# A change to a kernel

A Trainium2 kernel in raw Bass. Each change is traced through the code before it is run; then its result is given, and at the end why.

## The inputs

From the reference program:

~~~python
kernel_name = 'mk_adaln_d4_jaxref_r8_b0dc43'
~~~

The reference program's inputs, by name, type and shape:

~~~text
L0_attn_x: float32 [16, 256, 128]
L0_attn_w_qkv: float32 [128, 384]
L0_attn_w_out: float32 [128, 128]
L0_attn_bandha_gate: float32 [16, 8]
L0_ffn_gate_w: float32 [64, 128]
L0_ffn_gate_bias: float32 [64]
L0_ffn_w_gate: float32 [64, 128, 64]
L0_ffn_w_up: float32 [64, 128, 64]
L0_ffn_w_down: float32 [64, 64, 128]
L0_c: float32 [16, 128]
L0_wmod: float32 [128, 768]
L1_attn_Wq: float32 [128, 256]
L1_attn_Wk: float32 [128, 256]
L1_attn_Wv: float32 [128, 256]
L1_attn_Wo: float32 [256, 128]
L1_attn_lambda_q1: float32 [16, 8]
L1_attn_lambda_k1: float32 [16, 8]
L1_attn_lambda_q2: float32 [16, 8]
L1_attn_lambda_k2: float32 [16, 8]
L1_attn_rms_scale: float32 [16]
L1_ffn_Wfc_s: float32 [128, 512]
L1_ffn_bfc_s: float32 [512]
L1_ffn_Wproj_s: float32 [512, 128]
L1_ffn_bproj_s: float32 [128]
L1_ffn_Wr: float32 [128, 8]
L1_ffn_Wfc: float32 [8, 128, 512]
L1_ffn_bfc: float32 [8, 512]
L1_ffn_Wproj: float32 [8, 512, 128]
L1_ffn_bproj: float32 [8, 128]
L1_c: float32 [16, 128]
L1_wmod: float32 [128, 768]
L2_attn_Wq: float32 [128, 128]
L2_attn_bq: float32 [128]
L2_attn_Wk: float32 [8, 128]
L2_attn_Wv: float32 [8, 128]
L2_attn_bv: float32 [8]
L2_attn_Wo: float32 [128, 128]
L2_attn_bo: float32 [128]
L2_ffn_g1: float32 [128]
L2_ffn_g2: float32 [128]
L2_ffn_wq: float32 [128, 128]
L2_ffn_wk: float32 [128, 32]
L2_ffn_wv: float32 [128, 32]
L2_ffn_wo: float32 [128, 128]
L2_ffn_gate: float32 [128, 4]
L2_ffn_w1: float32 [4, 128, 384]
L2_ffn_w2: float32 [4, 384, 128]
L2_ffn_w3: float32 [4, 128, 384]
L2_c: float32 [16, 128]
L2_wmod: float32 [128, 768]
L3_attn_ln1_w: float32 [128]
L3_attn_ln1_b: float32 [128]
L3_attn_wq: float32 [128, 128]
L3_attn_bq: float32 [128]
L3_attn_wk: float32 [128, 128]
L3_attn_bk: float32 [128]
L3_attn_wv: float32 [128, 128]
L3_attn_bv: float32 [128]
L3_attn_wo: float32 [128, 128]
L3_attn_bo: float32 [128]
L3_attn_ln2_w: float32 [128]
L3_attn_ln2_b: float32 [128]
L3_attn_fc_w: float32 [128, 512]
L3_attn_fc_b: float32 [512]
L3_attn_proj_w: float32 [512, 128]
L3_attn_proj_b: float32 [128]
L3_ffn_w_router: float32 [8, 128]
L3_ffn_w1: float32 [8, 128, 176]
L3_ffn_w2: float32 [8, 176, 128]
L3_ffn_w3: float32 [8, 128, 176]
L3_c: float32 [16, 128]
L3_wmod: float32 [128, 768]
~~~

## The kernel

This version passes the check below. Parts that the changes do not touch are left out, as marked.

~~~python
from contextlib import ExitStack
import numpy as np
import concourse.bass as bass
from concourse import mybir
P = 128
F32 = mybir.dt.float32
BF16 = mybir.dt.bfloat16
ALU = mybir.AluOpType
ACT = mybir.ActivationFunctionType
AX = mybir.AxisListType.X
NB, T, D = 16, 256, 128
NTOK = NB * T
HD = 8
NEG = -1.0e30
# ... lines 15 to 18 left out
C_ID, C_MEAN, C_TRI, C_COS, C_SIN = 0, 128, 256, 384, 640
# ... lines 20 to 37 left out
    up, lo = np.array([2.0 ** 36, 2.0 ** -17, 0.0]), np.array([0.0, -2.0 ** -16, -2.0 ** 37])
    k[MAX0 - 32:MAX0 - 30] = 1.0
    for tile, row in ((0, 50 - 32), (1, 57 - 32)):
        for n in range(4):
            q[row + n, tile], k[row + n, tile] = i // 27 == n, -2.0 ** 64 * (i // 27 > n)
    row = FREE - 32
# ... lines 44 to 48 left out
def bits16(a):
    u = np.ascontiguousarray(a, np.float32).view(np.uint32)
    u = ((u + 0x7FFF + ((u >> 16) & 1)) >> 16).astype(np.uint16)
    return np.ascontiguousarray(u).view(np.float32)
class Chip:
    def __init__(self, nc, ctx, ins):
        self.nc, self.ctx, self.ins = nc, ctx, ins
        self.sems, self.free = {}, []
        self.XT = self.sb("XT", [P, NTOK])
        self.HT = self.sb("HT", [P, NTOK])
        self.CST = self.sb("CST", [P, C_END])
        self.MOD = self.sb("MOD", [P, 4, 6, NB])
# ... lines 61 to 63 left out
        self.bank = [ctx.enter_context(nc.psum_tensor(f"bank{i}", [P, 512], F32)) for i in range(8)]
        self.ID = self.CST[:, C_ID:C_ID + P]
        self.MEAN = self.CST[:, C_MEAN:C_MEAN + P]
    def sb(self, name, shape, dt=F32, ctx=None):
        return (ctx or self.ctx).enter_context(self.nc.sbuf_tensor(name, shape, dt))
    def sem(self, name):
        if name not in self.sems:
            self.sems[name] = self.ctx.enter_context(self.nc.semaphore(name))
        return self.sems[name]
def start_phase(c, x_in):
    nc, b = c.nc, c.bank
    G = 4
# ... lines 76 to 80 left out
        SG = c.sb("SGm", [P, 4, 2, NB], ctx=ctx)
# ... lines 82 to 86 left out
        x_turned, x_copied = c.sem("x_turned"), c.sem("x_copied")
        xv = x_in.rearrange("b (g p) d -> p (b g) d", p=P)
        block = ctx.enter_context(nc.Block())
        @block.sync
        def _(sp):
            sp.dma_start(c.CST[:, :], c.ins["consts"]).then_inc(const_in, 16)
            for g in range(NG):
                sp.dma_start(XS[:, g, :, :], xv[:, g * G:(g + 1) * G, :]).then_inc(x_landed[g], 16)
        @block.scalar
        def _(act):
            for l in range(4):
                act.dma_start(CT[:, l, :], c.ins[f"cT{l}"]).then_inc(mod_in, 16)
                act.dma_start(WM[:, l, :], c.ins[f"wmod{l}"]).then_inc(mod_in, 16)
            act.wait_ge(mod_in, 16 * 8)
            nc.scalar.activation(SC[:, :, :], CT[:, :, :], ACT.Silu).then_inc(silu_ready, 1)
        @block.gpsimd
        def _(pool):
            nc.gpsimd.memset(c.HALF[:, :], -0.5).then_inc(const_ready, 1)
            nc.gpsimd.memset(c.ONES[:, :], 1.0).then_inc(const_ready, 1)
        @block.tensor
        def _(pe):
            pe.wait_ge(const_in, 16)
            for g in range(NG):
                pe.wait_ge(x_landed[g], 16)
                if g >= 2:
                    pe.wait_ge(x_copied, g - 1)
                for k in range(G):
                    m = pe.transpose(b[g % 2][:, k * P:(k + 1) * P], XS[:, g, k, :], c.ID)
                m.then_inc(x_turned, 1)
            pe.wait_ge(silu_ready, 1)
            for l in range(4):
                for j in range(6):
                    m = pe.matmul(b[2][:, (l * 6 + j) * NB:(l * 6 + j + 1) * NB],
                                  WM[:, l, j * D:(j + 1) * D], SC[:, l, :], start=True, stop=True)
            m.then_inc(mod_mm, 1)
# ... lines 122 to 143 left out
    G = 4
# ... lines 145 to 149 left out
        block = ctx.enter_context(nc.Block())
        @block.tensor
        def _(pe):
            for g in range(NG):
                if g >= 2:
                    pe.wait_ge(o_copied, g - 1)
                for k in range(G):
                    t = g * G + k
                    m = pe.transpose(b[g % 2][:, k * P:(k + 1) * P], c.XT[:, t * P:(t + 1) * P], c.ID)
                m.then_inc(o_turned, 1)
        @block.vector
        def _(v):
            for g in range(NG):
                v.wait_ge(o_turned, g + 1)
                v.tensor_copy(XS[:, g, :, :].rearrange("p k d -> p (k d)"), b[g % 2][:, :]).then_inc(o_copied, 1)
        @block.sync
        def _(sp):
            for g in range(NG):
                sp.wait_ge(o_copied, g + 1)
                sp.dma_start(ov[:, g * G:(g + 1) * G, :], XS[:, g, :, :]).then_inc(o_out, 16)
            sp.wait_ge(o_out, 16 * NG)
class Signal:
    def __init__(self, sem):
        self.sem, self.base, self.per = sem, 0, 1
    def value(self, b, k=None):
        return b * self.per + (self.base + (self.per if k is None else k))
def after(eng, signal, b, k=None):
    value = signal.value(b, k)
    if not isinstance(value, int) or value > 0:
        eng.wait_ge(signal.sem, value)
def signals(c, **per):
    found = []
    for name, n in per.items():
        s = c.free.pop() if c.free else Signal(c.sem(name))
        s.per = n
        found.append(s)
    return found
def close(c, found, n=NB):
    for s in found:
        s.base += n * s.per
    c.free.extend(reversed(found))
def attention_phase(c, cfg):
    nc, bank = c.nc, c.bank
# ... lines 193 to 206 left out
    R2 = cfg["CW"] // P
# ... lines 208 to 216 left out
    with ExitStack() as ctx:
        sb = lambda name, shape, dt=F32: c.sb(cfg["name"] + name, shape, dt, ctx)
# ... lines 219 to 224 left out
        VE, RS, DG = sb("VE", [P, 2]), sb("RS", [P, 2]), sb("DG", [P, 2, P])
# ... lines 226 to 230 left out
        M2 = sb("M2", [HG, 2, 2, T], BF16)
# ... lines 232 to 246 left out
            HM, OH, SG, SGM, GATE = sb("HM", [P, P]), sb("OH", [P, T]), sb("SG", [P, 1]), sb("SGM", [P, P]), sb("GATE", [P, T])
        if diff:
            CX2 = sb("CX2", [P, 2, 4, VW])
            LQ = sb("LQ", [P, 4, 16, HD])
            LS, LE, NLAM = sb("LS", [P, 2, 16]), sb("LE", [P, 2, 16]), sb("NLAM", [P, 16])
            CSQ = sb("CSQ", [P, 2, 16, VW])
            CM, CR = sb("CM", [P, 2, 16]), sb("CR", [P, 2, 16])
        w_in, zeroed, vx_ones, sg_ready, sgm_ready, gate_mm, gate_ready, ls_ready, le_ready, lam_ready = (
            c.sem(cfg["name"][0:2] + n) if n in ("w_in", "zeroed", "vx_ones") else c.sem(n)
            for n in ("w_in", "zeroed", "vx_ones", "sg_ready", "sgm_ready", "gate_mm", "gate_ready",
                      "ls_ready", "le_ready", "lam_ready"))
        rows_in, rows_ready = c.sem(cfg["name"][0:2] + "rows_in"), c.sem(cfg["name"][0:2] + "rows_ready")
        S = signals(c, mean_ready=int(centered), xc_ready=int(centered), sq_ready=1, var_ready=1, ve_ready=1, rs_ready=1, dg_ready=1, bc_ready=1,
                    xn_ready=1, h_ready=1, qk_ready=QK, qk_copied=QK, half_ready=int(bool(rope)), rope_ready=int(bool(rope)),
                    hi_ready=R, res_ready=R, mid_ready=R, lo_ready=R, parts_sent=16 * 14, parts_sent_1=16 * 12 * (R - 1),
                    v_ready=1, v_copied=1, s_ready=NH, s_used=NH, nmq_ready=4 * int(causal), mt_ready=2, mhi_ready=2, mlo_ready=2, m_sent_0=16 * 2, m_sent_1=16 * 2,
                    st_ready=NH, p_ready=NH, pv_done=NU, ct_ready=NS, t_ready=NS, rc_ready=NS, cx_ready=NS,
                    dif_ready=2 * NS * DF, csq_ready=DF, cm_ready=2 * DF, cr_ready=DF, cxn_ready=DF,
# ... lines 265 to 290 left out
        tok = lambda b: slice(b * T, (b + 1) * T) if isinstance(b, int) else bass.ds(b * T, T)
        one = lambda b: slice(b, b + 1) if isinstance(b, int) else bass.ds(b, 1)
# ... lines 293 to 326 left out
        block = ctx.enter_context(nc.Block())
# ... lines 328 to 766 left out
def tok(b, n=T):
    return slice(b * n, (b + 1) * n) if isinstance(b, int) else bass.ds(b * n, n)
def one(b):
    return slice(b, b + 1) if isinstance(b, int) else bass.ds(b, 1)
def norm_phase(c, cfg, NT, LG=None, prefetch=()):
    nc, bank, SRC, centered = c.nc, c.bank, cfg["nsrc"], cfg["ncentered"]
    E = cfg.get("E", 0) if LG is not None else 0
    with ExitStack() as ctx:
        sb = lambda name, shape, dt=F32: c.sb(cfg["name"] + "n" + name, shape, dt, ctx)
        XC, SQ, XN = sb("XC", [P, 4, T]), sb("SQ", [P, 2, T]), sb("XN", [P, T])
        H = sb("H", [P, 4, T])
        VE, RS, DG = sb("VE", [P, 2, 2]), sb("RS", [P, 2, 2]), sb("DG", [P, 2, 2, P])
        COL, WR = sb("COL", [P, 2]), sb("WR", [P, max(E, 1)])
        S = signals(c, n_mean=int(centered), n_xc=int(centered), n_sq=1, n_var=1, n_ve=1, n_rs=1, n_dg=1, n_bc=1, n_xn=1,
                    n_h=1, n_copied=1, n_logits=int(E > 0), n_lg=int(E > 0))
        mean, xc, sq, var, ve, rs, dg, bc, xn, hr, copied, logits, lg = S
        w_in = c.sem(cfg["name"] + "n_w_in")
# ... lines 784 to 794 left out
        block = ctx.enter_context(nc.Block())
        @block.sync
        def _(sp):
            for dst, src in loads:
                sp.dma_start(dst, c.ins[src]).then_inc(w_in, 16)
            for dst, src, sem in prefetch:
                sp.dma_start(dst, c.ins[src]).then_inc(sem, 16)
# ... lines 802 to 833 left out
        def _(pool):
            def step(t, m):
                if has(-1, t):
                    d = (m - 1) % 2
                    after(pool, ve, t - 1)
                    after(pool, dg, t - 3)
                    nc.gpsimd.tensor_tensor(RS[:, d, :], VE[:, d, :], c.HALF[:, 0:2], ALU.pow).then_inc(rs.sem, 1)
            steps(pool, step)
        @block.scalar
        def _(act):
            def step(t, m):
                if has(0, t):
                    if centered:
                        after(act, xc, t)
                    after(act, var, t - 2)
                    nc.scalar.activation(SQ[:, m % 2, :], XC[:, m, :] if centered else SRC[:, tok(t)], ACT.Square).then_inc(sq.sem, 1)
                if has(-4, t):
                    after(act, hr, t - 4)
                    nc.scalar.copy(NT[:, tok(t - 4)], H[:, m % 4, :]).then_inc(copied.sem, 1)
            steps(act, step)
# ... lines 854 to 898 left out
NT_TILES = NTOK // P
def combine_phase(c, cfg, LG, CB3, CBF):
    nc, bank, E, name = c.nc, c.bank, cfg["E"], cfg["name"]
    N = NT_TILES
    G = 8
    with ExitStack() as ctx:
        sb = lambda nm, shape, dt=F32: c.sb(name + "c" + nm, shape, dt, ctx)
        PB, W = sb("PB", [P, N, E]), sb("W", [P, N, E])
        R1, R2, R3, R4 = (sb(f"R{k}", [P, N]) for k in range(4))
        GG = G if E == 64 else E
        KEY = sb("KEY", [P, N, GG])
        RK, SELG, CMP = sb("RK", [P, N, GG]), sb("SELG", [P, N, GG]), sb("CMP", [P, N, GG, GG])
        EP = min(E, 32)
# ... lines 912 to 915 left out
            SFC, BIAS, M8 = sb("SFC", [P, N, E]), sb("BIAS", [P, E]), sb("M8", [P, N, 8])
            T1, SEL = sb("T1", [P, N, E]), sb("SEL", [P, N, E])
            M1, M2, CNT, GB = (sb(nm, [P, N, 8]) for nm in ("M1", "M2", "CNT", "GB"))
            RUN = sb("RUN", [P, N, E])
        r_in, r_act, r_step, r_run, r_pos, r_val, r_t, r_hi, r_res, r_mid, r_lo, r_z, r_tm = (
            c.sem("r_" + nm) for nm in ("in", "act", "step", "run", "pos", "val", "t", "hi", "res", "mid", "lo", "z", "tm"))
        base = c.counts
        b0 = dict(base)
        block = ctx.enter_context(nc.Block())
        bc3 = lambda a, n: a.unsqueeze(2).to_broadcast([P, N, n])
        loads = [(BIAS[:, :], "rbias")] if E == 64 else []
        @block.sync
        def _(sp):
            for dst, src in loads:
                sp.dma_start(dst, c.ins[src]).then_inc(r_in, 16)
        @block.gpsimd
        def _(pool):
            nc.gpsimd.memset(CB3[:, :, :], 0.0).then_inc(r_z, 1)
# ... lines 934 to 978 left out
        def _(v):
            count = [b0["step"]]
            def then(ins):
                count[0] += 1
                ins.then_inc(r_step, 1)
                v.wait_ge(r_step, count[0])
# ... lines 985 to 994 left out
            if E == 64:
                v.wait_ge(r_act, b0["act"] + 1)
                g4 = lambda a: a.rearrange("p n (g k) -> p (n g) k", g=8)
                gb = lambda a: a.rearrange("p n g -> p (n g)").unsqueeze(2).to_broadcast([P, N * 8, 8])
                sfc = g4(SFC[:, :, :])
# ... lines 1000 to 1034 left out
                    last = v.scalar_tensor_tensor(w, bank[q][:, :], cfg["CAP"] - 0.5, w, ALU.is_lt, ALU.mult)
# ... lines 1036 to 1069 left out
def experts_phase(c, cfg, NT, W1, W3, W2, CB3, CBF, w_in, nw):
    nc, bank, name = c.nc, c.bank, cfg["name"]
    NCH, sel, glu, fn = cfg["NCH"], cfg["sel"], cfg["glu"], cfg["fn"]
    F = 512
    NI = NTOK // F
    new = [s is not None and (m == 0 or sel[m - 1] != s) for m, s in enumerate(sel)]
    NBC = sum(new)
    kth = [sum(new[:m + 1]) - 1 for m in range(NCH)]
    gated = [s is not None for s in sel]
    NGT = sum(gated)
# ... lines 1080 to 1083 left out
    with ExitStack() as ctx:
        sb = lambda nm, shape, dt=F32: c.sb(name + "e" + nm, shape, dt, ctx)
        SG, HS, T1 = sb("SG", [P, 2, F]), sb("HS", [P, 4, F]), sb("T1", [P, F])
# ... lines 1087 to 1094 left out
        S = signals(c, e_g=NCH, e_u=NCH * int(glu), e_act=NCH, e_bc=NBC, e_t1=NCH * int(glu), e_hs=NGT, e_dn=NCH,
# ... lines 1096 to 1108 left out
        block = ctx.enter_context(nc.Block())
        @block.sync
        def _(sp):
            for dst, src in small:
                sp.dma_start(dst, c.ins[src]).then_inc(s_in, 16)
        @block.gpsimd
        def _(pool):
            if NBC:
                nc.gpsimd.dma_start(SELB[:, :, :].rearrange("p k x -> p (k x)"), c.ins[cfg["selector"]]).then_inc(sel_in, 16)
        @block.tensor
        def _(pe):
# ... lines 1120 to 1123 left out
            def up(i, j, m):
# ... lines 1125 to 1140 left out
            def down(i, j, m):
                if gated[m]:
                    after(pe, hs_ready, i, gi[m] + 1)
                else:
                    after(pe, act_done, i, m + 1)
                if m == 0:
                    after(pe, y_used, i - 2)
                mm = pe.matmul(bank[6 + j][:, :], W2[:, m, :], HS[:, m % 4, :], start=(m == 0), stop=(m == NCH - 1 and CBF is None))
                mm.then_inc(dn_done.sem, 1)
                if m == NCH - 1 and CBF is not None:
                    pe.matmul(bank[6 + j][:, :], BPJ[:, :], CBF[:, tok(i, F)], start=False, stop=True).then_inc(y_ready.sem, 1)
# ... lines 1152 to 1162 left out
        def _(act):
            act.wait_ge(s_in, 16 * len(small))
            def step(i, j):
                for m in range(NCH):
                    q = (j * NCH + m) % 2
                    after(act, g_ready, i, m + 1)
                    if glu:
                        after(act, t1_ready, i, m - 1)
                    elif gated[m]:
                        after(act, hs_ready, i - 1 if m == 0 else i, gi[(m - 1) % NCH])
                    if not gated[m]:
                        slot_used(act, i, m)
                    dst = HS[:, m % 4, :] if not gated[m] else SG[:, q, :]
                    nc.scalar.activation(dst, bank[q][:, :], fn, bias=FB[:, m:m + 1] if cfg.get("hbias") else 0.0)\
                        .then_inc(act_done.sem, 1)
            steps(act, step)
        @block.vector
        def _(v):
# ... lines 1181 to 1217 left out
def linear_attention_phase(c, NT):
    nc, bank = c.nc, c.bank
    N = NT_TILES
    with ExitStack() as ctx:
        sb = lambda nm, shape, dt=F32: c.sb("l" + nm, shape, dt, ctx)
        WQKV, BIAS, WO, BO = sb("WQKV", [P, 384]), sb("BIAS", [1, 384]), sb("WO", [P, P]), sb("BO", [P, 1])
        X, V, RL, EX, FQK = sb("X", [P, 2, P]), sb("V", [P, 2, P]), sb("RL", [P, 256]), sb("EX", [P, 256]), sb("F", [P, 2, 256])
        M1, M2 = sb("M1", [P, 2, 8, 8, 16]), sb("M2", [P, 16, 8, 8])
        KV, KS, NUM, DQ = sb("KV", [P, 8, 8]), sb("KS", [P, 8]), sb("NUM", [P, 16, 8]), sb("DQ", [P, 16, 8])
        DN, RD, AT, ATT = sb("DN", [P, 16]), sb("RD", [P, 16]), sb("AT", [P, 2, P]), sb("ATT", [P, P])
        w_in = c.sem("l_w_in")
        S = signals(c, l_x=1, l_p=1, l_v=1, l_rl=1, l_ex=1, l_f=1, l_m1=1, l_kv=1, l_ks=1, l_m2=1, l_num=1,
                    l_dq=1, l_dn=2, l_rd=1, l_at=1, l_t=1, l_att=1, l_o=1, l_y=1)
        xr, pr, vr, rl, ex, fr, m1, kv, ks, m2, num, dq, dn, rd, at, tr, att, orr, yr = S
# ... lines 1232 to 1241 left out
        block = ctx.enter_context(nc.Block())
        @block.sync
        def _(sp):
            for dst, src in loads:
                sp.dma_start(dst, c.ins[src]).then_inc(w_in, 16)
        @block.scalar
        def _(act):
            def step(t, p):
                if has(1, t):
# ... lines 1251 to 1256 left out
                    nc.scalar.copy(V[:, 1 - p, :], bank[1 - p][:, 256:384]).then_inc(vr.sem, 1)
                if has(-1, t):
                    after(act, tr, t - 1)
                    after(act, orr, t - 2)
                    nc.scalar.copy(ATT[:, :], bank[2][:, 0:P]).then_inc(att.sem, 1)
                if has(2, t):
                    b, j = t + 2, p
                    after(act, pr, b - 2)
                    nc.scalar.copy(X[:, j, :], NT[:, tok(b, P)]).then_inc(xr.sem, 1)
            steps(act, step)
        @block.tensor
        def _(pe):
            pe.wait_ge(w_in, 16 * len(loads))
            def step(t, p):
                if has(-1, t):
# ... lines 1272 to 1274 left out
                    pe.transpose(bank[2][:, 0:P], AT[:, j, :], c.ID).then_inc(tr.sem, 1)
# ... lines 1276 to 1286 left out
        def _(pool):
            def step(t, p):
                if has(1, t):
                    b, j = t + 1, 1 - p
                    fk = FQK[:, j, P:2 * P].rearrange("p (h d) -> p d h", d=8).unsqueeze(2).to_broadcast([P, 8, 8, 16])
                    vv = V[:, j, :].rearrange("p (h e) -> p e h", e=8).unsqueeze(1).to_broadcast([P, 8, 8, 16])
                    after(pool, vr, b)
                    after(pool, fr, b)
                    after(pool, kv, b - 2)
                    nc.gpsimd.tensor_tensor(M1[:, j, :, :, :], fk, vv, ALU.mult).then_inc(m1.sem, 1)
            steps(pool, step)
        @block.vector
        def _(v):
            v.wait_ge(w_in, 16 * len(loads))
            def step(t, p):
                if has(1, t):
# ... lines 1303 to 1306 left out
                    v.scalar_tensor_tensor(FQK[:, j, :], EX[:, :], 1.0, RL[:, :], ALU.min, ALU.add).then_inc(fr.sem, 1)
                if has(0, t):
                    after(v, m1, t)
                    after(v, m2, t - 1)
                    v.tensor_reduce(KV[:, :, :], M1[:, p, :, :, :], AX, ALU.add).then_inc(kv.sem, 1)
                    after(v, dq, t - 1)
                    v.tensor_reduce(KS[:, :], FQK[:, p, P:2 * P].rearrange("p (h d) -> p d h", d=8), AX, ALU.add).then_inc(ks.sem, 1)
                if has(0, t):
# ... lines 1315 to 1317 left out
                    v.tensor_tensor(DQ[:, :, :], FQK[:, p, 0:P].rearrange("p (h d) -> p h d", d=8),
                                    KS[:, :].unsqueeze(1).to_broadcast([P, 16, 8]), ALU.mult).then_inc(dq.sem, 1)
                    after(v, kv, t)
                    after(v, num, t - 1)
                    v.tensor_tensor(M2[:, :, :, :], fq, kve, ALU.mult).then_inc(m2.sem, 1)
                    after(v, dq, t)
                    v.tensor_reduce(DN[:, :], DQ[:, :, :], AX, ALU.add).then_inc(dn.sem, 1)
                    after(v, m2, t)
                    v.tensor_reduce(NUM[:, :, :], M2[:, :, :, :], AX, ALU.add).then_inc(num.sem, 1)
                    after(v, dn, t, 1)
                    v.tensor_scalar(DN[:, :], DN[:, :], 1e-6, None, ALU.add).then_inc(dn.sem, 1)
                    after(v, dn, t)
                    v.reciprocal(RD[:, :], DN[:, :]).then_inc(rd.sem, 1)
# ... lines 1331 to 1335 left out
                if has(0, t):
# ... lines 1337 to 1339 left out
                    v.tensor_tensor(AT[:, p, :].rearrange("p (h e) -> p h e", h=16), NUM[:, :, :],
                                    RD[:, :].unsqueeze(2).to_broadcast([P, 16, 8]), ALU.mult).then_inc(at.sem, 1)
            steps(v, step)
    close(c, S, N)
def ffn(c, cfg):
    with ExitStack() as ctx:
        sb = lambda nm, shape, dt=F32: c.sb(cfg["name"] + nm, shape, dt, ctx)
        NCH, E = cfg["NCH"], cfg.get("E")
        NT = sb("NT", [P, NTOK])
        W1, W2 = sb("W1", [P, NCH * P]), sb("W2", [P, NCH, P])
        W3 = sb("W3", [P, NCH * P]) if cfg["glu"] else None
        w_in = c.sem(cfg["name"] + "w_in")
        loads = [(W1[:, :], cfg["w1"], w_in), (W2[:, :, :].rearrange("p m d -> p (m d)"), cfg["w2"], w_in)]
        if cfg["glu"]:
            loads.append((W3[:, :], cfg["w3"], w_in))
        CB3 = sb("CB3", [P, 2 if E == 64 else 1, NTOK], BF16) if E else None
        CBF = sb("CBF", [8, NTOK]) if cfg.get("ebias") else None
        with ExitStack() as inner:
            LG = c.sb(cfg["name"] + "LG", [P, NT_TILES, E], F32, inner) if E else None
            norm_phase(c, cfg, NT, LG, loads)
# ... lines 1360 to 1365 stand in the diff
        c = Chip(nc, ctx, ins)
        nc.disable_value_cache = True
        start_phase(c, ins["x"])
        ln = dict(centered=True, eps=1e-5)
        xnorm = dict(nsrc=c.XT, ncentered=True, neps=1e-5)
        hnorm = dict(nsrc=c.HT, ncentered=True, neps=1e-5)
# ... lines 1372 to 1379 stand in the diff
                    sel=[m // 4 for m in range(32)] + [None] * 4, glu=False, fn=ACT.Gelu_apprx_tanh,
                    w1="w1_1", w2="w2_1", selector="sel1", hbias="hb1", ybias="yb1", ebias="eb1"))
        attention_phase(c, dict(ln, name="a2", score_slots=8, layer=2, NH=16, HK=1, HV=1, VW=8, CW=128, causal=False,
                                bq="bq2", bv="bv2", bo="bo2", wq="wq2", wk="wk2", wv="wv2", wo="wo2", src=c.XT, dst=c.XT))
        norm_phase(c, dict(xnorm, name="h2", layer=2, nmod=3), c.HT)
        attention_phase(c, dict(name="a4", score_slots=8, layer=2, centered=False, eps=rms["neps"], NH=16, HK=16, HV=4, VW=8, CW=128,
                                causal=True, rope=True, plain=True, gain="g1", wq="wq4", wk="wk4", wv="wv4", wo="wo4",
                                src=c.HT, dst=c.HT))
        ffn(c, dict(rms, name="f2", layer=2, gmod=5, ngain="g2", wr="wr2", E=4, renorm=True, NCH=12,
                    sel=[m // 3 for m in range(12)], glu=True, fn=ACT.Silu, w1="w1_2", w3="w3_2", w2="w2_2",
                    selector="sel2", plus=True))
        norm_phase(c, dict(xnorm, name="h3", layer=3, nmod=0), c.HT)
        with ExitStack() as part:
            NT = c.sb("NT3", [P, NTOK], F32, part)
            norm_phase(c, dict(hnorm, name="i3", ngain="ln1w", nshift="ln1b"), NT)
            linear_attention_phase(c, NT)
        ffn(c, dict(hnorm, name="f4", layer=3, gmod=2, ngain="ln2w", nshift="ln2b", NCH=4, sel=[None] * 4, glu=False,
                    fn=ACT.Gelu, w1="w1_4", w2="w2_4", hbias="hb4", ybias="yb4", plus=True))
        ffn(c, dict(xnorm, name="f3", layer=3, nmod=3, gmod=5, wr="wr3", E=8, renorm=False, NCH=11,
                    sel=list(range(11)), glu=True, fn=ACT.Silu, w1="w1_3", w3="w3_3", w2="w2_3", selector="sel3"))
        end_phase(c, out)
def layout(x):
# ... lines 1402 to 1431 left out
    swap = lambda w: w.reshape(D, -1, 2, HD // 2)[:, :, ::-1].reshape(w.shape)
    wq, wk = x["L2_ffn_wq"], np.repeat(x["L2_ffn_wk"].reshape(D, 4, HD), 4, axis=1).reshape(D, -1)
    i["wq4"] = f(np.concatenate([heads(wq, 16), heads(swap(wq), 16)], 1))
    i["wk4"] = f(np.concatenate([heads(wk, 16), heads(swap(wk), 16)], 1))
    i["wv4"], i["wo4"], i["g1"], i["g2"] = f(np.repeat(x["L2_ffn_wv"].reshape(D, 4, 1, HD), 2, axis=2).reshape(D, -1)), f(x["L2_ffn_wo"]), col(x["L2_ffn_g1"]), col(x["L2_ffn_g2"])
    i["wqkv3"] = f(np.concatenate([x[f"L3_attn_w{k}"] for k in "qkv"], 1))
    i["bqkv3"] = f(np.concatenate([x[f"L3_attn_b{k}"] for k in "qkv"]).reshape(1, -1))
    i["wo3"], i["bo3"] = f(x["L3_attn_wo"]), col(x["L3_attn_bo"])
    for n in ("ln1", "ln2"):
        i[n + "w"], i[n + "b"] = col(x[f"L3_attn_{n}_w"]), col(x[f"L3_attn_{n}_b"])
# ... lines 1442 to 1448 stand in the diff
    i["hb1"] = f(np.concatenate([chunks(x["L1_ffn_bfc"]), chunks(x["L1_ffn_bfc_s"])], 1))
    i["wr1"], i["yb1"], i["eb1"] = f(x["L1_ffn_Wr"]), col(x["L1_ffn_bproj_s"]), f(x["L1_ffn_bproj"])
    i["w1_2"], i["w3_2"], i["w2_2"], i["wr2"] = up(x["L2_ffn_w1"]), up(x["L2_ffn_w3"]), down(x["L2_ffn_w2"]), f(x["L2_ffn_gate"])
# ... lines 1452 to 1459 stand in the diff
        for p in range(P):
            s[(m * P + p) // width % 32:P:32, m, p] = 1.0
    return s.reshape(P, -1)
def kernel(**inputs):
    import concourse.bacc as _bacc
    from concourse.bass_utils import run_bass_kernel_spmd as _run
    nc = _bacc.Bacc("TRN2", target_bir_lowering=False, num_devices=1)
    arrays = layout(inputs)
    ins = {n: nc.dram_tensor(f"in_{n}", a.shape, mybir.dt.from_np(a.dtype), kind="ExternalInput").ap()
# ... lines 1469 to 1473 left out
~~~

## The check

Each version is built for the chip and then run in the instruction-level simulator with its race detector on. The run must end, and the outputs must be finite and agree with the reference within bounds. A version can fail by a data race, a semaphore race, a deadlock, NaN or inf, wrong values, a read of memory that it has not written, or a refusal by the build. The simulator fills memory that was never written with NaN and refuses most reads of bytes that still belong to an earlier tile.

## Change 1, to the kernel above

~~~diff
--- before.py
+++ after.py
@@ -1360,6 +1360,342 @@
             if E:
                 combine_phase(c, cfg, LG, CB3, CBF)
         experts_phase(c, cfg, NT, W1, W3, W2, CB3, CBF, w_in, len(loads))
+def sparse_ffn(c, cfg):
+    nc, bank = c.nc, c.bank
+    E, N, CAP = 64, NT_TILES, cfg["CAP"]
+    G, NQ = 8, 16
+    ROW, DUMMY = D + E, P
+    NC4 = N // 4
+    with ExitStack() as outer:
+        ob = lambda nm, shape, dt=F32: c.sb("s" + nm, shape, dt, outer)
+        W13, W2 = ob("W13", [P, E, P]), ob("W2", [P, E // 2, P])
+        IDX = ob("IDX", [P, E], mybir.dt.int32)
+        w_in = c.sem("s_w_in")
+        XW = nc.dram_tensor("rows_and_weights", (DUMMY + NTOK, ROW), F32, kind="Internal").ap()
+        ACC = [nc.dram_tensor(f"sums{a}", (DUMMY + NTOK, D), F32, kind="Internal").ap() for a in range(2)]
+        NT = c.HT
+        with ExitStack() as ctx:
+            sb = lambda nm, shape, dt=F32: c.sb("r" + nm, shape, dt, ctx)
+            LG = sb("LG", [P, N, E])
+            norm_phase(c, cfg, NT, LG, [(W13[:, :, :].rearrange("p e x -> p (e x)"), "w13_0", w_in),
+                                        (W2[:, :, :].rearrange("p e x -> p (e x)"), cfg["w2"], w_in)])
+            XTM, ZT = sb("XTM", [P, N, ROW]), sb("ZT", [P, D])
+            PB, SFC, T1 = sb("PB", [P, N, E]), sb("SFC", [P, N, E]), sb("T1", [P, N, E])
+            BIAS, M8 = sb("BIAS", [P, E]), sb("M8", [P, N, 8])
+            M1, M2, CNT, GB, KEY, RK, SELG = (sb(nm, [P, N, 8]) for nm in ("M1", "M2", "CNT", "GB", "KEY", "RK", "SELG"))
+            CMP = sb("CMP", [P, N, G, G])
+            R1, R2 = sb("R1", [P, N]), sb("R2", [P, N])
+            SEL, RUN = sb("SEL", [P, N, E], BF16), sb("RUN", [P, N, E], BF16)
+            LOW, ONE = sb("LOW", [P, P], BF16), sb("ONE", [P, P], BF16)
+            DG = sb("DG", [P, N, E], BF16)
+            DA, DB = (LG[:, :, :].rearrange("p n e -> p (n e)").bitcast(BF16)[:, h * N * E:(h + 1) * N * E].rearrange("p (n e) -> p n e", e=E)
+                      for h in range(2))
+            OHA, OHB = sb("OHA", [P, N // 4 * G, 16, 8], BF16), sb("OHB", [P, 16, N // 4, E], BF16)
+            TAB = sb("TAB", [P, 28])
+            TS = sb("TS", [P, 8, 16])
+            LH = CMP[:, 0:16, :, :].rearrange("p n a b -> p (n a b)").rearrange("p (g a b) -> p g a b", g=8, a=8)
+            V1, V2 = sb("V1", [P, E]), sb("V2", [P, E])
+            S = signals(c, s_r_in=48, s_zeroed=4, s_zero_out=64, s_xw_out=64, s_pb=1, s_x_turned=8, s_x_copied=8, s_sel=1, s_run=N - 1,
+                        s_pos=4, s_step=0, s_w=1, s_hot=16, s_hot_used=4, s_lh=1, s_flipped=1)
+            (r_in, zeroed, zero_out, xw_out, pb_ready, x_turned, x_copied, sel_ready, run_ready, pos_ready, step_done, w_ready, hot_ready,
+             hot_used, lh_ready, flipped) = S
+            U32 = T1[:, :, :].bitcast(mybir.dt.int32)
+            A32 = SFC[:, :, :].bitcast(mybir.dt.int32)
+            bc3 = lambda a, n: a.unsqueeze(2).to_broadcast([P, N, n])
+            block = ctx.enter_context(nc.Block())
+            @block.sync
+            def _(sp):
+                sp.dma_start(BIAS[:, :], c.ins["rbias"]).then_inc(r_in.sem, 16)
+                sp.dma_start(TAB[:, :], c.ins["slots"]).then_inc(r_in.sem, 16)
+                sp.dma_start(DG[:, :, :].rearrange("p n e -> p (n e)").bitcast(F32), c.ins["tiles"]).then_inc(r_in.sem, 16)
+                after(sp, zeroed, 0, 1)
+                for a in range(2):
+                    sp.dma_start(ACC[a].rearrange("(n p) d -> p n d", p=P),
+                                 ZT[:, :].unsqueeze(1).to_broadcast([P, N + 1, D])).then_inc(zero_out.sem, 16)
+                sp.dma_start(XW[0:DUMMY, 0:D], ZT[:, :]).then_inc(zero_out.sem, 16)
+                sp.dma_start(XW[0:DUMMY, D:ROW], ZT[:, 0:E]).then_inc(zero_out.sem, 16)
+                after(sp, w_ready, 0, 1)
+                after(sp, x_copied, 0, 8)
+                for q in range(4):
+                    sp.dma_start(XW[DUMMY + q * 8 * P:DUMMY + (q + 1) * 8 * P, :].rearrange("(n p) d -> p n d", p=P),
+                                 XTM[:, 8 * q:8 * q + 8, :]).then_inc(xw_out.sem, 16)
+                after(sp, xw_out, 0, 16 * 4)
+                after(sp, zero_out, 0, 16 * 4)
+            @block.gpsimd
+            def _(pool):
+                nc.gpsimd.memset(ZT[:, :], 0.0).then_inc(zeroed.sem, 1)
+                nc.gpsimd.memset(RUN[:, 0, :], 0.0).then_inc(zeroed.sem, 1)
+                nc.gpsimd.memset(ONE[:, :], 1.0).then_inc(zeroed.sem, 1)
+                nc.gpsimd.tensor_copy(LOW[:, :], c.CST[:, C_TRI:C_TRI + P]).then_inc(zeroed.sem, 1)
+            @block.scalar
+            def _(act):
+                nc.scalar.activation(PB[:, :, :], LG[:, :, :], ACT.Sigmoid).then_inc(pb_ready.sem, 1)
+                for g in range(8):
+                    after(act, x_turned, 0, g + 1)
+                    nc.scalar.copy(XTM[:, 4 * g:4 * g + 4, 0:D], bank[g % 2][:, :].rearrange("p (n d) -> p n d", n=4)).then_inc(x_copied.sem, 1)
+            @block.tensor
+            def _(pe):
+                for g in range(8):
+                    if g >= 2:
+                        after(pe, x_copied, 0, g - 1)
+                    for k in range(4):
+                        t = 4 * g + k
+                        mm = pe.transpose(bank[g % 2][:, k * P:(k + 1) * P], NT[:, t * P:(t + 1) * P], c.ID)
+                    mm.then_inc(x_turned.sem, 1)
+                after(pe, zeroed, 0, 4)
+                after(pe, sel_ready, 0, 1)
+                after(pe, run_ready, 0, N - 1)
+                flat = lambda a, q: a[:, 8 * q:8 * q + 8, :].rearrange("p n e -> p (n e)")
+                for q in range(4):
+                    pe.matmul(bank[4 + q][:, :], LOW[:, :], flat(SEL, q), start=True, stop=False)
+                    pe.matmul(bank[4 + q][:, :], ONE[:, :], flat(RUN, q), start=False, stop=True).then_inc(pos_ready.sem, 1)
+                for k in range(4):
+                    after(pe, hot_ready, 0, 4 * (k + 1))
+                    for n in range(NC4):
+                        for g in range(G):
+                            mm = pe.matmul(bank[2 + g // 4][:, g % 4 * P:(g % 4 + 1) * P], OHA[:, G * n + g, :, :].rearrange("p a e -> p (a e)"), OHB[:, :, n, 8 * g:8 * g + 8],
+                                           start=(k == n == 0 and g % 4 == 0), stop=(k == 3 and n == NC4 - 1), skip_group_check=True)
+                    mm.then_inc(hot_used.sem, 1)
+                after(pe, lh_ready, 0, 1)
+                after(pe, x_copied, 0, 8)
+                for g in range(G):
+                    mm = pe.matmul(bank[0][:, 8 * g:8 * g + 8], LH[:, g, :, :].rearrange("p a b -> p (a b)"), TAB[:, 16:24], start=True, stop=True)
+                mm.then_inc(flipped.sem, 1)
+            @block.vector
+            def _(v):
+                count = [0]
+                def then(ins):
+                    count[0] += 1
+                    ins.then_inc(step_done.sem, 1)
+                    after(v, step_done, 0, count[0])
+                after(v, r_in, 0, 16 * 3)
+                after(v, pb_ready, 0, 1)
+                g4 = lambda a: a.rearrange("p n (g k) -> p (n g) k", g=8)
+                gb = lambda a: a.rearrange("p n g -> p (n g)").unsqueeze(2).to_broadcast([P, N * 8, 8])
+                pg = lambda a: a.rearrange("p n g -> p (n g)")
+                sfc = g4(SFC[:, :, :])
+                then(v.tensor_tensor(SFC[:, :, :], PB[:, :, :], BIAS[:, :].unsqueeze(1).to_broadcast([P, N, E]), ALU.add))
+                then(v.tensor_reduce(pg(M1[:, :, :]), sfc, AX, ALU.max))
+                then(v.tensor_tensor(g4(T1[:, :, :]), sfc, gb(M1[:, :, :]), ALU.is_equal))
+                then(v.tensor_reduce(pg(CNT[:, :, :]), g4(T1[:, :, :]), AX, ALU.add))
+                then(v.scalar_tensor_tensor(T1[:, :, :], T1[:, :, :], NEG, SFC[:, :, :], ALU.mult, ALU.add))
+                then(v.tensor_reduce(pg(M2[:, :, :]), g4(T1[:, :, :]), AX, ALU.max))
+                then(v.tensor_scalar(CNT[:, :, :], CNT[:, :, :], 1.5, None, ALU.is_gt))
+                then(v.tensor_scalar(GB[:, :, :], CNT[:, :, :], -1.0, 1.0, ALU.mult, ALU.add))
+                then(v.tensor_tensor(CNT[:, :, :], CNT[:, :, :], M1[:, :, :], ALU.mult))
+                then(v.tensor_tensor(M2[:, :, :], M2[:, :, :], GB[:, :, :], ALU.mult))
+                then(v.tensor_tensor(M2[:, :, :], M2[:, :, :], CNT[:, :, :], ALU.add))
+                then(v.tensor_tensor(KEY[:, :, :], M1[:, :, :], M2[:, :, :], ALU.add))
+                for a in range(G):
+                    if a:
+                        v.tensor_tensor(CMP[:, :, a, 0:a], KEY[:, :, 0:a], KEY[:, :, a:a + 1].to_broadcast([P, N, a]), ALU.is_ge)
+                    made = v.tensor_tensor(CMP[:, :, a, a:G], KEY[:, :, a:G], KEY[:, :, a:a + 1].to_broadcast([P, N, G - a]), ALU.is_gt)
+                then(made)
+                then(v.tensor_reduce(RK[:, :, :], CMP[:, :, :, :], AX, ALU.add))
+                then(v.tensor_scalar(SELG[:, :, :], RK[:, :, :], 3.5, None, ALU.is_lt))
+                then(v.tensor_scalar(GB[:, :, :], SELG[:, :, :], -NEG, NEG, ALU.mult, ALU.add))
+                then(v.tensor_tensor(g4(T1[:, :, :]), sfc, gb(GB[:, :, :]), ALU.add))
+                for n in range(N):
+                    made = v.max(M8[:, n, :], T1[:, n, :])
+                then(made)
+                for n in range(N):
+                    made = v.match_replace(SFC[:, n, :], M8[:, n, :], T1[:, n, :], 3.0 * NEG)
+                then(made)
+                then(v.tensor_tensor(SEL[:, :, :], SFC[:, :, :], T1[:, :, :], ALU.not_equal))
+                v.tensor_copy(RUN[:, 1, :], SEL[:, 0, :]).then_inc(run_ready.sem, 1)
+                for n in range(2, N):
+                    after(v, run_ready, 0, n - 1)
+                    v.tensor_tensor(RUN[:, n, :], RUN[:, n - 1, :], SEL[:, n - 1, :], ALU.add).then_inc(run_ready.sem, 1)
+                v.tensor_copy(V1[:, :], SEL[:, 0, :]).then_inc(sel_ready.sem, 1)
+                then(v.tensor_tensor(PB[:, :, :], PB[:, :, :], SEL[:, :, :], ALU.mult))
+                then(v.tensor_reduce(R1[:, :], PB[:, :, :], AX, ALU.add))
+                then(v.tensor_scalar(R1[:, :], R1[:, :], 1e-20, None, ALU.add))
+                then(v.reciprocal(R2[:, :], R1[:, :]))
+                then(v.tensor_scalar(R2[:, :], R2[:, :], 2.5, None, ALU.mult))
+                v.tensor_tensor(XTM[:, :, D:ROW], PB[:, :, :], bc3(R2[:, :], E), ALU.mult).then_inc(w_ready.sem, 1)
+                after(v, pos_ready, 0, 4)
+                for q in range(4):
+                    made = v.scalar_tensor_tensor(U32[:, 8 * q:8 * q + 8, :], SEL[:, 8 * q:8 * q + 8, :], -4096.0,
+                                                  bank[4 + q][:, :].rearrange("p (n e) -> p n e", n=8), ALU.mult, ALU.add)
+                then(made)
+                then(v.tensor_scalar(A32, U32, 4, None, ALU.arith_shift_right))
+                then(v.tensor_copy(DA, A32))
+                then(v.tensor_scalar(A32, U32, 15, None, ALU.bitwise_and))
+                then(v.tensor_copy(DB, A32))
+                g8 = lambda a, part: a[:, part, :].rearrange("p n (g e) -> p (n g) e", g=G)
+                for k in range(4):
+                    part = slice(k * NC4, (k + 1) * NC4)
+                    if k:
+                        after(v, hot_used, 0, k)
+                    for a in range(8):
+                        v.tensor_scalar(OHA[:, :, a, :], g8(DA, part), a - 256.0, TAB[:, 24:25], ALU.is_equal, ALU.mult)
+                        made = v.tensor_scalar(OHA[:, :, 8 + a, :], g8(DA, part), a - 256.0, None, ALU.is_equal)
+                    made.then_inc(hot_ready.sem, 1)
+                    for b in range(16):
+                        made = v.tensor_scalar(OHB[:, b, :, :], DB[:, part, :], float(b), None, ALU.is_equal)
+                    made.then_inc(hot_ready.sem, 1)
+                    after(v, hot_ready, 0, 4 * k + 2)
+                    for a in range(8):
+                        made = v.tensor_tensor(OHA[:, :, 8 + a, :], OHA[:, :, 8 + a, :], g8(DG, part), ALU.mult)
+                    made.then_inc(hot_ready.sem, 2)
+                after(v, hot_used, 0, 4)
+                same = TAB[:, 0:8].unsqueeze(1).to_broadcast([P, 64, 8])
+                for h in range(2):
+                    made = v.tensor_tensor(SFC[:, 8 * h:8 * h + 8, :].rearrange("p n e -> p (n e)").rearrange("p (x e) -> p x e", e=8),
+                                           bank[2 + h][:, :].rearrange("p (x e) -> p x e", e=8), same, ALU.mult)
+                then(made)
+                then(v.tensor_reduce(TS[:, :, :].rearrange("p g b -> p (g b)"),
+                                     SFC[:, 0:16, :].rearrange("p n e -> p (n e)").rearrange("p (x e) -> p x e", e=8), AX, ALU.add))
+                v.tensor_tensor(LH, TS[:, :, :].unsqueeze(2).to_broadcast([P, 8, 8, 16]),
+                                TAB[:, 8:16].unsqueeze(1).unsqueeze(3).to_broadcast([P, 8, 8, 16]), ALU.mult).then_inc(lh_ready.sem, 1)
+                after(v, flipped, 0, 1)
+                then(v.tensor_copy(V1[:, :], bank[0][:, 0:E]))
+                then(v.tensor_scalar(V2[:, :], V1[:, :], 0.5, TAB[:, 26:27], ALU.is_gt, ALU.mult))
+                then(v.scalar_tensor_tensor(IDX[:, :], V1[:, :], TAB[:, 25:26], V2[:, :], ALU.add, ALU.add))
+                step_done.per = count[0]
+        with ExitStack() as ctx:
+            sb = lambda nm, shape, dt=F32: c.sb("x" + nm, shape, dt, ctx)
+            XG, XT4, SG, HM = sb("XG", [P, 4, 4, ROW]), sb("XGT", [P, 2, 4, P]), sb("SG", [P, 2, 4, 64]), sb("HM", [P, 2, 4, 64])
+            HTR, Y, LD = sb("HTR", [P, 2, 2, P]), sb("Y", [P, 4, 4, D]), sb("LD", [P, N, 2, D])
+            LS = sb("LS", [P, 2, 4, D])
+            S2 = signals(c, **{f"s_sums{g}": 32 for g in range(8)},
+                         s_turned=NQ, s_t_copied=NQ, s_up=NQ, s_silu=NQ, s_h=NQ, s_h_turned=NQ, s_h_copied=NQ, s_down=NQ, s_y=NQ,
+                         s_summed=8, s_sum_turned=8, s_x=16)
+            rows_in, added, sums_in = [c.sem(f"s_rows{k}") for k in range(4)], [c.sem(f"s_added{a}") for a in range(2)], S2[0:8]
+            (turned, turned_copied, up_done, silu_done, h_done, h_turned, h_copied, down_done, y_copied, summed, sum_turned, x_updated) = S2[8:]
+            block = ctx.enter_context(nc.Block())
+            @block.gpsimd
+            def _(pool):
+                def gather(q):
+                    for e in range(4 * q, 4 * q + 4):
+                        nc.gpsimd.indirect_dma_start(XG[:, q % 4, e % 4, :], None, XW[:, :], bass.IndirectOffsetOnAxis(IDX[:, e:e + 1], 0),
+                                                     bounds_check=DUMMY + NTOK - 1, oob_is_err=True).then_inc(rows_in[q % 4], 16)
+                def scatter(q):
+                    after(pool, y_copied, 0, q + 1)
+                    for e in range(4 * q, 4 * q + 4):
+                        if e >= 2:
+                            pool.wait_ge(added[e % 2], 16 * (e // 2))
+                        nc.gpsimd.indirect_dma_start(ACC[e % 2][:, :], bass.IndirectOffsetOnAxis(IDX[:, e:e + 1], 0), Y[:, q % 4, e % 4, :], None,
+                                                     bounds_check=DUMMY + NTOK - 1, oob_is_err=True, compute_op=ALU.add).then_inc(added[e % 2], 16)
+                for q in range(4):
+                    gather(q)
+                for q in range(NQ):
+                    scatter(q)
+                    if q + 4 < NQ:
+                        gather(q + 4)
+            @block.tensor
+            def _(pe):
+                pe.wait_ge(w_in, 32)
+                for t in range(NQ + 3):
+                    q = t
+                    if q < NQ:
+                        pe.wait_ge(rows_in[q % 4], 64 * (q // 4 + 1))
+                        if q >= 2:
+                            after(pe, turned_copied, 0, q - 1)
+                        for k in range(4):
+                            mm = pe.transpose(bank[q % 2][:, k * P:(k + 1) * P], XG[:, q % 4, k, 0:D], c.ID)
+                        mm.then_inc(turned.sem, 1)
+                    q = t - 1
+                    if 0 <= q < NQ:
+                        after(pe, turned_copied, 0, q + 1)
+                        if q >= 2:
+                            after(pe, h_copied, 0, q - 1)
+                        for k in range(4):
+                            mm = pe.matmul(bank[2 + q % 2][:, k * P:(k + 1) * P], XT4[:, q % 2, k, :], W13[:, 4 * q + k, :], start=True, stop=True)
+                        mm.then_inc(up_done.sem, 1)
+                    q = t - 2
+                    if 0 <= q < NQ:
+                        after(pe, h_done, 0, q + 1)
+                        for k in range(2):
+                            mm = pe.transpose(bank[2 + q % 2][:, k * P:(k + 1) * P],
+                                              HM[:, q % 2, 2 * k:2 * k + 2, :].rearrange("p e i -> p (e i)"), c.ID)
+                        mm.then_inc(h_turned.sem, 1)
+                    q = t - 3
+                    if 0 <= q < NQ:
+                        after(pe, h_copied, 0, q + 1)
+                        if q >= 2:
+                            after(pe, y_copied, 0, q - 1)
+                        for k in range(4):
+                            half = slice(64 * (k % 2), 64 * (k % 2) + 64)
+                            mm = pe.matmul(bank[4 + 2 * (q % 2) + k % 2][:, k // 2 * P:(k // 2 + 1) * P], HTR[half, q % 2, k // 2, :], W2[half, 2 * q + k // 2, :],
+                                           start=True, stop=True)
+                        mm.then_inc(down_done.sem, 1)
+                for g in range(8):
+                    after(pe, summed, 0, g + 1)
+                    if g >= 2:
+                        after(pe, x_updated, 0, 2 * (g - 1))
+                    for k in range(4):
+                        mm = pe.transpose(bank[g % 2][:, k * P:(k + 1) * P], LS[:, g % 2, k, :], c.ID)
+                    mm.then_inc(sum_turned.sem, 1)
+            @block.scalar
+            def _(act):
+                for t in range(NQ + 1):
+                    q = t
+                    if q < NQ:
+                        after(act, turned, 0, q + 1)
+                        if q >= 2:
+                            after(act, up_done, 0, q - 1)
+                        nc.scalar.copy(XT4[:, q % 2, :, :].rearrange("p k t -> p (k t)"), bank[q % 2][:, :]).then_inc(turned_copied.sem, 1)
+                    q = t - 1
+                    if q >= 0:
+                        after(act, up_done, 0, q + 1)
+                        if q >= 2:
+                            after(act, h_done, 0, q - 1)
+                        nc.scalar.activation(SG[:, q % 2, :, :], bank[2 + q % 2][:, :].rearrange("p (k x) -> p k x", k=4)[:, :, 0:64], ACT.Silu)\
+                            .then_inc(silu_done.sem, 1)
+            @block.vector
+            def _(v):
+                for t in range(NQ + 2):
+                    q = t
+                    if q < NQ:
+                        after(v, silu_done, 0, q + 1)
+                        v.wait_ge(rows_in[q % 4], 64 * (q // 4 + 1))
+                        if q >= 2:
+                            after(v, h_turned, 0, q - 1)
+                        for k in range(4):
+                            made = v.scalar_tensor_tensor(HM[:, q % 2, k, :], SG[:, q % 2, k, :], XG[:, q % 4, k, D + 4 * q + k:D + 4 * q + k + 1],
+                                                          bank[2 + q % 2][:, k * P + 64:(k + 1) * P], ALU.mult, ALU.mult)
+                        made.then_inc(h_done.sem, 1)
+                    q = t - 1
+                    if 0 <= q < NQ:
+                        after(v, h_turned, 0, q + 1)
+                        if q >= 2:
+                            after(v, down_done, 0, q - 1)
+                        v.tensor_copy(HTR[:, q % 2, :, :].rearrange("p k t -> p (k t)"), bank[2 + q % 2][:, 0:2 * P]).then_inc(h_copied.sem, 1)
+                    q = t - 2
+                    if 0 <= q < NQ:
+                        after(v, down_done, 0, q + 1)
+                        if q >= 4:
+                            for a in range(2):
+                                v.wait_ge(added[a], 16 * 2 * (q - 3))
+                        for h in range(2):
+                            made = v.tensor_copy(Y[:, q % 4, h:4:2, :], bank[4 + 2 * (q % 2) + h][:, 0:2 * P].rearrange("p (k d) -> p k d", k=2))
+                        made.then_inc(y_copied.sem, 1)
+                l = cfg["layer"]
+                def update(g):
+                    after(v, sum_turned, 0, g + 1)
+                    for n in range(2):
+                        b = 2 * g + n
+                        v.scalar_tensor_tensor(c.XT[:, tok(b)], bank[g % 2][:, n * T:(n + 1) * T], c.MOD[:, l, cfg["gmod"], one(b)], c.XT[:, tok(b)],
+                                               ALU.mult, ALU.add).then_inc(x_updated.sem, 1)
+                for g in range(8):
+                    after(v, sums_in[g], 0, 32)
+                    if g >= 2:
+                        after(v, sum_turned, 0, g - 1)
+                    v.tensor_tensor(LS[:, g % 2, :, :], LD[:, 4 * g:4 * g + 4, 0, :], LD[:, 4 * g:4 * g + 4, 1, :], ALU.add).then_inc(summed.sem, 1)
+                    if g:
+                        update(g - 1)
+                update(7)
+            @block.sync
+            def _(sp):
+                for a in range(2):
+                    sp.wait_ge(added[a], 16 * E // 2)
+                for g in range(8):
+                    for a in range(2):
+                        sp.dma_start(LD[:, 4 * g:4 * g + 4, a, :], ACC[a][DUMMY + 4 * g * P:DUMMY + 4 * (g + 1) * P, :].rearrange("(n p) d -> p n d", p=P))\
+                            .then_inc(sums_in[g].sem, 16)
+    close(c, S, 1)
+    close(c, S2, 1)
 _OUT = (NB, T, D)
 def build(nc, ins, out):
     with ExitStack() as ctx:
@@ -1372,8 +1708,7 @@
         rms = dict(nsrc=c.HT, ncentered=False, neps=1.1920928955078125e-07)
         attention_phase(c, dict(ln, name="a0", score_slots=8, layer=0, NH=16, HK=16, HV=16, VW=8, CW=128, causal=True,
                                 gate="gate0", wq="wq0", wk="wk0", wv="wv0", wo="wo0", src=c.XT, dst=c.XT))
-        ffn(c, dict(xnorm, name="f0", layer=0, nmod=3, gmod=5, wr="wr0", E=64, CAP=128, NCH=32,
-                    sel=list(range(32)), glu=True, fn=ACT.Silu, w1="w1_0", w3="w3_0", w2="w2_0", selector="sel0"))
+        sparse_ffn(c, dict(xnorm, name="f0", layer=0, nmod=3, gmod=5, wr="wr0", E=64, CAP=128, w2="w2_0"))
         attention_phase(c, dict(ln, name="a1", score_slots=21, layer=1, NH=32, HK=32, HV=16, VW=16, CW=256, causal=True, diff=True,
                                 cscale="cscale", wq="wq1", wk="wk1", wv="wv1", wo="wo1", src=c.XT, dst=c.XT))
         ffn(c, dict(xnorm, name="f1", layer=1, nmod=3, gmod=5, wr="wr1", E=8, renorm=True, NCH=36,
@@ -1442,7 +1777,8 @@
     up = lambda w: f(w.transpose(1, 0, 2).reshape(D, -1))
     down = lambda w: f(w.reshape(-1, P, D).transpose(1, 0, 2).reshape(P, -1))
     chunks = lambda b: f(b.reshape(-1, P).T)
-    i["w1_0"], i["w3_0"], i["w2_0"] = up(x["L0_ffn_w_gate"]), up(x["L0_ffn_w_up"]), down(x["L0_ffn_w_down"])
+    i["w13_0"], i["w2_0"] = up(np.concatenate([x["L0_ffn_w_gate"], x["L0_ffn_w_up"]], 2)), down(x["L0_ffn_w_down"])
+    i["slots"], i["tiles"] = slot_tables(), bits16(np.broadcast_to(np.repeat(np.arange(NT_TILES), 64), (P, NT_TILES * 64)))
     i["wr0"], i["rbias"] = f(x["L0_ffn_gate_w"].T), f(np.broadcast_to(x["L0_ffn_gate_bias"], (P, 64)))
     i["w1_1"] = f(np.concatenate([up(x["L1_ffn_Wfc"]), x["L1_ffn_Wfc_s"]], 1))
     i["w2_1"] = f(np.concatenate([down(x["L1_ffn_Wproj"]), down(x["L1_ffn_Wproj_s"])], 1))
@@ -1452,8 +1788,15 @@
     i["w1_3"], i["w3_3"], i["w2_3"], i["wr3"] = up(x["L3_ffn_w1"]), up(x["L3_ffn_w3"]), down(x["L3_ffn_w2"]), f(x["L3_ffn_w_router"].T)
     i["w1_4"], i["w2_4"] = f(x["L3_attn_fc_w"]), down(x["L3_attn_proj_w"])
     i["hb4"], i["yb4"] = chunks(x["L3_attn_fc_b"]), col(x["L3_attn_proj_b"])
-    i["sel0"], i["sel1"], i["sel2"], i["sel3"] = selector(64, 64, 32), selector(8, 128, 8), selector(4, 128, 4), selector(8, 176, 11)
+    i["sel1"], i["sel2"], i["sel3"] = selector(8, 128, 8), selector(4, 128, 4), selector(8, 176, 11)
     return i
+def slot_tables():
+    s, r = np.zeros((P, 28), np.float32), np.arange(P)
+    w, a, e = r // 64, r // 8 % 8, r % 8
+    for k in range(8):
+        s[:, k], s[:, 8 + k], s[:, 16 + k] = e == k, a == k, (e == k) * np.where(w, 128.0, 1.0)
+    s[:, 24], s[:, 25], s[:, 26] = r + 1, r, 127 - r
+    return s
 def selector(E, width, n):
     s = np.zeros((P, n, P), np.float32)
     for m in range(n):
~~~

### Trace

1. Hunks.
- Hunk 1 adds `sparse_ffn`. It has DRAM tensors `XW` and `ACC[0..1]`, and outer tiles `W13`, `W2`, `IDX`. A routing block uses banks 0-7 and signals `S`. An expert block uses `XG`, `XT4`, `SG`, `HM`, `HTR`, `Y`, `LD`, `LS`, signals `S2`, and semaphores `rows_in` and `added`.
- Hunk 2 replaces the layer 0 `ffn` call by `sparse_ffn`, with `NT = c.HT`.
- Hunk 3 adds inputs `w13_0`, `slots`, `tiles`.
- Hunk 4 drops `sel0` and adds `slot_tables`.

2. Does SBUF hold the routing block? KiB per partition:
- Resident: `XT` 16, `HT` 16, `MOD` 1.5, `CST` at least 2.5.
- Outer: `W13` 32, `W2` 16, `IDX` 0.25.
- Block: `LG` 8, `XTM` 24, `PB`/`SFC`/`T1` 24, eight [P,32,8] tiles 8, `CMP` 8, `SEL`/`RUN`/`DG` 12, `OHA` 16, `OHB` 16, small tiles about 3.

The sum is about 203 plus the rest of `CST` and the unprinted tiles. `C_END` is left out, so the total cannot be formed in bytes. The Trainium skill, "SBUF — State Buffer", gives about 208 usable. The margin is thin and a refusal remains possible. The expert block needs about 70 over the 85 resident and fits.

3. Are there enough semaphores? The change adds about 43 names, and `signals` pops from `c.free` first. After `a0` closes, the free list holds dozens, so growth is small. `S` is not closed before `S2` is drawn, so no semaphore is shared between them. `close` adds `per`, and each `per` has to equal the increments:
- `s_zeroed` 4, `s_zero_out` 64, `s_xw_out` 64, `s_r_in` 48.
- `s_run` 1+30 = 31.
- `s_hot` (1+1+2)·4 = 16.
- `s_x` 16, each `s_sums` 32.
- `step_done.per` is set to `count[0]`.

All of them match.

4. Sync queue of the routing block. `after(sp, zeroed, 0, 1)` waits for the `ZT` memset, the first Pool increment. The Pool increments come from one engine in program order. `r_in` is waited only at its full value, 48. The `XW` stores wait on `w_ready` 1 and `x_copied` 8. The final waits on 64 and 64 cover `XW` and the `ACC` zeroing before the block ends. Rows 0-127 and 128-4223 of `XW` are disjoint and all written.

5. Vector routing chain. `then` orders each step after the previous one.
- `tensor_copy(RUN[:, 1, :], SEL[:, 0, :])` follows the `SEL` step.
- For n=2 the wait is on 1, and for n=31 on 30.
- `RUN[:, 0]` comes from Pool and is read only by PE, after `zeroed` 4.
- The `V1` copy is overwritten later behind many waits.
- `DA`/`DB` overwrite `LG`, whose reader, the Sigmoid, is covered by `pb_ready`.
- The `U32` write into `T1` follows its last read, in the waited `not_equal` step.
- `A32` is written, read, rewritten and read again, with `then` at each step.
- `LH` aliases `CMP`, last read in the waited `RK` step.

No unordered access appears.

6. One-hot loop.
- For k=0 the increments give 1, 2, then 4. `after(v, hot_ready, 0, 2)` precedes the in-place multiply, and PE waits for 4.
- For k=3 the vector wait is 14 and the PE wait is 16.
- The rewrite for k waits on `hot_used` k.

Every waited value is one the semaphore reaches exactly.

7. Is the accumulation in banks 2 and 3 sound? `start` is set only for g=0 and g=4 at k=n=0. The Trainium skill, "PSUM — Partial Sum Buffer", states that this clears the bits of the whole bank, so groups on other columns overwrite at their first matmul. The columns are disjoint, which is the allowed idiom. The moving operand `OHB[:, :, n, 8g:8g+8]` is 16×8 = 128 columns. The bank 0 flip waits on `x_copied` 8, after ACT's last read of it.

8. Index values.
- A selected token has U = pos − 4096, so `DA` = pos//16 − 256. It matches `a - 256` for pos < 128, which is the capacity.
- Values −256..−249 are exact in bf16. Larger positions never round onto them. Unselected entries are non-negative.
- The upper one-hots carry p+1 ≤ 128 and n ≤ 31, both exact.
- The diagonal mask gives `TS[(w,a,e), g, b]`. `LH` places it at column a·16+b = pos. The flip gives V1 = (p+1) + 128n.
- For slot r, IDX = V1 + r + (127 − r) = 128 + 128n + p. An empty slot gives r, a dummy row.

Indices are unique within each DMA and at most 4223. Whether `C_TRI` is strictly triangular is left out. An inclusive triangle would shift the capacity by one and give wrong values.

9. Can a gather overwrite `XG` in use? `gather(q+4)` follows `scatter(q)`, whose wait is `y_copied` q+1. That wait lies behind `down_done`, `h_copied`, `h_turned`, `h_done` and `turned` for q, so both readers of slot q%4 are finished. `rows_in[0]` is waited at 64, 128, 192 and 256, and the next four increments are issued only after the prior wait has passed. `IDX` was finished in the earlier block.

10. Scatters. Before e, Pool waits `added[e%2]` ≥ 16·(e//2), which is every earlier add on that accumulator. Only one is in flight per semaphore, so each multiple of 16 has one meaning. For the `Y` rewrite, q=4 waits 32 on both (e=0..3), and q=15 waits 384 (q ≤ 11). Sync waits `16 * E // 2` = 512, the 32 scatters per accumulator.

11. Banks 2/3 in the expert block.
- The up matmul for q waits `h_copied` q−1, the copy of q−2, which lies behind its Silu and `HM` reads.
- ACT's Silu precedes the vector read through `silu_done`.
- The h transpose waits `h_done` q+1.

Could PE and the vector engine block each other? At t=2, PE's up(1) needs no vector signal and hT(0) needs `h_done` 1. At t=3, up(2) needs `h_copied` 1, which the vector engine gives at its t=1 after `silu_done` 2. That in turn needs up(1), already issued. The `Y` wait at q=4 needs scatter(0), which needs only `y_copied` 1. No cycle forms.

12. Down matmuls. The row halves 0-63 and 64-127 write banks 4/5 (or 6/7), so different row tiles never share a bank. The `down` layout puts expert 2m on partitions 0-63 of chunk m, which agrees with `half` and `2 * q + k // 2`. `Y[..., h:4:2]` takes k = h and h+2 from bank h. Reuse waits on `y_copied` q−1.

13. Final transposes into banks 0/1. ACT's last reads are ordered through `turned_copied` 16, which PE already waited for. At g=2, PE waits `x_updated` 2, which is update(0), issued at vector g=1. The `LS` rewrite waits `sum_turned` g−1.

14. Operand legality.
- Pool touches no PSUM.
- Each vector instruction has at most one PSUM tensor.
- Accumulating and indirect DMAs are issued from GpSimd.
- The `tiles` DMA goes through an F32 view, so it involves no cast.
- The bf16 add into `RUN` holds counts ≤ 31, which are exact. The Trainium skill does not say whether the builder refuses such an add, or the integer immediates of the shift.

15. Weighing. No fault follows from the printed lines. The open risks, in order, are the thin SBUF margin or a builder refusal, and then the unseen triangle. The riskiest new access is the accumulating scatter into `ACC`, closed by `pool.wait_ge(added[e % 2], 16 * (e // 2))`. The forecast is a pass.

Verdict before the run: it passes the check (chance of passing: 62 in 100).

### Result

The version passed the check. It also gave the right result on a Trainium2 chip.

## Why change 1 passed

A near version failed with a data race:

~~~text
PsumBankConflict: PSUM bank conflict (core 0): PE WRITE(bank6) and the earlier PE WRITE(bank6) both use PSUM bank 6, partitions 0-31, and nothing orders them: the earlier instruction is PE instruction #2874 and engine PE is only synchronized with PE instructions through #2863. PSUM collision: two Tensor Engine matmuls from different row tiles (stationary operands at SBUF partitions 0 and 64, tiling mode 64x128) write the same PSUM bank quadrant (partitions 0-127 and 0-127) without ordering. The PE array runs different row tiles of one tiling mode concurrently; on trn2 this is NRT error 1004 (PSUM_COLLISION) at 4 or more fp32 columns per matmul and silently wrong sums at 1-2 columns.
[cut]
~~~

From that version to this one (the hunks that bear on the fault; 3 others are left out):

~~~diff
--- before.py
+++ after.py
@@ -1620,5 +1618,5 @@
                         for k in range(4):
                             half = slice(64 * (k % 2), 64 * (k % 2) + 64)
-                            mm = pe.matmul(bank[6 + q % 2][:, k * P:(k + 1) * P], HTR[half, q % 2, k // 2, :], W2[half, 2 * q + k // 2, :],
+                            mm = pe.matmul(bank[4 + 2 * (q % 2) + k % 2][:, k // 2 * P:(k // 2 + 1) * P], HTR[half, q % 2, k // 2, :], W2[half, 2 * q + k // 2, :],
                                            start=True, stop=True)
                         mm.then_inc(down_done.sem, 1)
@@ -1671,5 +1669,7 @@
                             for a in range(2):
                                 v.wait_ge(added[a], 16 * 2 * (q - 3))
-                        v.tensor_copy(Y[:, q % 4, :, :].rearrange("p k d -> p (k d)"), bank[6 + q % 2][:, :]).then_inc(y_copied.sem, 1)
+                        for h in range(2):
+                            made = v.tensor_copy(Y[:, q % 4, h:4:2, :], bank[4 + 2 * (q % 2) + h][:, 0:2 * P].rearrange("p (k d) -> p k d", k=2))
+                        made.then_inc(y_copied.sem, 1)
                 l = cfg["layer"]
                 def update(g):
~~~

The tightest place is the down projection. `half = slice(64 * (k % 2), 64 * (k % 2) + 64)` alternates the stationary operand `HTR[half, q % 2, k // 2, :]` between SBUF partitions 0 and 64, so consecutive matmuls belong to different row tiles.

The rule comes from the message and from the Trainium skill, "PSUM — Partial Sum Buffer", which agree: different row tiles of one tiling mode run concurrently and must not write one bank quadrant without ordering. Queue order on TensorE is not enough.

The near version wrote all four matmuls to `bank[6 + q % 2]` on disjoint columns. At q=0, k=0 (partition 0) and k=1 (partition 64) both wrote bank 6 with no semaphore between them, likely the pair in the message.

The passing version writes `bank[4 + 2 * (q % 2) + k % 2]`. The term `k % 2` picks both the half and the bank, so banks 4 and 6 receive only the partition-0 tile, and banks 5 and 7 only the partition-64 tile. `Y[:, q % 4, h:4:2, :]` gathers k = h and h+2 back from bank `4 + 2 * (q % 2) + h`. Reuse at q waits on `after(pe, y_copied, 0, q - 1)`, the copy of q−2.

The trace in hindsight. Step 12 decided it: "different row tiles never share a bank", the condition that the near version broke.

Step 5 is loose in "`then` orders each step after the previous one": the `CMP`, `max` and `match_replace` loops wait only on their last instruction, which holds because the instructions inside each loop write disjoint slices and the vector engine's queue is strict FIFO, so the last instruction's increment covers the earlier ones.

Steps 2 and 8 rested on left-out lines (`C_END`, the contents of `C_TRI`). Step 3 guessed the size of the free list, and step 14 left the builder's behaviour open. The pass settles the SBUF margin, the semaphore count, the bf16 add and the shift immediates. It settles the triangle for these inputs.

To carry over. When a change adds matmuls of one tiling mode whose stationary operands start at different partitions (0 and 64), check that each row tile writes its own PSUM bank or bank quadrant, or that a wait or an explicit drain separates them. Disjoint columns and TensorE queue order do not protect them.
